# A change to a kernel

A Trainium2 kernel in raw Bass. Each change is traced through the code before it is run; then its result is given, and at the end why.

## The inputs

The reference program's inputs, by name, type and shape:

~~~text
L0_attn_x: float32 [16, 512, 128]
L0_attn_qkv_w: float32 [384, 128]
L0_attn_out_w: float32 [128, 128]
L0_attn_hex_w: float32 [6, 128]
L0_attn_hamming_lambda_logit: float32 []
L0_attn_q6_w: float32 [6, 128]
L0_attn_transforms: float32 [7, 6, 6]
L0_attn_transform_weights: float32 [16, 7]
L0_attn_scale_logit: float32 []
L0_attn_sips_alpha: float32 [1]
L0_attn_sips_beta: float32 [1]
L0_ffn_Wr: float32 [8, 128]
L0_ffn_br: float32 [8]
L0_ffn_W1: float32 [8, 512, 128]
L0_ffn_b1: float32 [8, 512]
L0_ffn_W2: float32 [8, 128, 512]
L0_ffn_b2: float32 [8, 128]
~~~

## The kernel

This version passes the check below. Parts that the changes do not touch are left out, as marked.

~~~python
from contextlib import ExitStack
import concourse.bass as bass
from concourse import mybir
F32 = mybir.dt.float32
BF16 = mybir.dt.bfloat16
I32 = mybir.dt.int32
U32 = mybir.dt.uint32
ALU = mybir.AluOpType
ACT = mybir.ActivationFunctionType
AX = mybir.AxisListType.X
P = 128
B, T, D = 16, 512, 128
H, HD = 16, 8
NT, NE6 = 7, 6
E, F = 8, 512
TT = T // P
NTOK = B * TT
FC = F // P
NSLOT = 72
FG = 3
HP = 32
QH = 4
NQ = H // QH
CH = 2 * T
NC = 5
NTERM = 6
QPART = (0, 0, 0, 1, 1, 2)
RK_ROWS = NTERM * HD
LK_ROWS = 2 * NTERM * NE6
NSHIFT = 3
SHIFT0 = RK_ROWS + LK_ROWS
ROWS = SHIFT0 + NSHIFT
HEX0 = 32
HAM0 = H * NE6
NA = HAM0 + 3 * NE6
SAFE_RANGE = 40.0
def chunk_parts():
    parts = []
    for j in range(QH):
        parts.append((j, 0, j, 0, 0))
        parts.append((j, T, j, 3, 3 * P))
        parts.append((j, T + P, j, 1, P))
        parts.append((QH, j * 2 * P, j, 2, 2 * P))
    return parts
PARTS = chunk_parts()
def build(nc, a, out):
    x_d = a["L0_attn_x"]
    with ExitStack() as ctx:
        def sb(name, shape, dt=F32):
            return ctx.enter_context(nc.sbuf_tensor(name, shape, dt))
        def sem(name):
            return ctx.enter_context(nc.semaphore(name))
        w1_d = nc.dram_tensor("w1_transposed_b1", [E, P, F + FC], F32, kind="Internal").ap()
        w2_d = nc.dram_tensor("w2_transposed_b2", [E, P, F + D], F32, kind="Internal").ap()
        mx_d = nc.dram_tensor("shift_parts", [2, NSHIFT, H * T], BF16, kind="Internal").ap()
        xt_d = nc.dram_tensor("xn_transposed", [B, P, T], F32, kind="Internal").ap()
        xs_d = nc.dram_tensor("x_sorted", [NSLOT * P, D], F32, kind="Internal").ap()
        ys_d = nc.dram_tensor("y_sorted", [NSLOT * P, D], F32, kind="Internal").ap()
        m_d = nc.dram_tensor("mix", [H, NE6 * NE6], F32, kind="Internal").ap()
        qp_d = nc.dram_tensor("q_parts", [2, 3, P, T], BF16, kind="Internal").ap()
        kp_d = nc.dram_tensor("k_parts", [2, 3, P, T], BF16, kind="Internal").ap()
        ap_d = nc.dram_tensor("a_parts", [2, 3, P, T], BF16, kind="Internal").ap()
        hp_d = nc.dram_tensor("h_parts", [2, 2, 3, NE6, T], BF16, kind="Internal").ap()
        ident = sb("ident", [P, P])
        z = sb("z", [P, NTOK, D])
        wqkvT = sb("wqkvT", [P, 3 * D])
        woT = sb("woT", [P, D])
        hexT = sb("hexT", [P, 64])
        mixS = sb("mixS", [64, P])
        par = sb("par", [P, 8])
        posu = sb("posu", [P, NTOK], U32)
        etile = sb("etile", [P, NSLOT], I32)
        flag = sb("flag", [1, 1], I32)
        mean = sb("mean", [P, NTOK])
        rstd = sb("rstd", [P, NTOK])
        S = sb("S", [P, 2, NC, CH])
        QS = [sb(f"QS{i}", [ROWS, H, T], BF16) for i in range(2)]
        LK = [sb(f"LK{i}", [ROWS, T], BF16) for i in range(2)]
        V1 = [sb(f"V1_{i}", [P, TT, H, HP]) for i in range(2)]
        ps = [ctx.enter_context(nc.psum_tensor(f"bank{i}", [P, T], F32)) for i in range(1)]
        raw = [ctx.enter_context(nc.psum_tensor(f"raw{i}", [P, CH], F32)) for i in range(2)]
        lin = [ctx.enter_context(nc.psum_tensor(f"lin{i}", [P, T], F32)) for i in range(2)]
        pv = ctx.enter_context(nc.psum_tensor("pv", [P, T], F32))
        misc = ps[0]
        setup(nc, a, out, locals())
        layer(nc, a, out, locals())
class Link:
    def __init__(self, eng, sem, base=0):
        self.eng, self.sem, self.n = eng, sem, base
    def __call__(self, ins):
        self.n = self.n + 1
        ins.then_inc(self.sem, 1)
        self.eng.wait_ge(self.sem, self.n)
def setup(nc, a, out, g):
    ident, z, wqkvT, woT, hexT, mixS, par = (g[k] for k in ("ident", "z", "wqkvT", "woT", "hexT", "mixS", "par"))
    posu, etile, flag, mean, rstd, S, V1 = (g[k] for k in ("posu", "etile", "flag", "mean", "rstd", "S", "V1"))
    QS, LK, raw, lin, pv, misc = (g[k] for k in ("QS", "LK", "raw", "lin", "pv", "misc"))
    w1_d, w2_d, xt_d, xs_d, m_d, x_d = (g[k] for k in ("w1_d", "w2_d", "xt_d", "xs_d", "m_d", "x_d"))
    SX = 9 * P * 2
    NCLEAR = NSLOT * D // SX
    with ExitStack() as ctx:
        def sb(name, shape, dt=F32):
            return ctx.enter_context(nc.sbuf_tensor(name, shape, dt))
        def sem(name):
            return ctx.enter_context(nc.semaphore(name))
        small_in, x_in, w_in, b1_in = sem("small_in"), [sem(f"x_in{i}") for i in range(4)], sem("w_in"), sem("b1_in")
        const_ok, cleared, zeros_ok = sem("const_ok"), sem("cleared"), sem("zeros_ok")
        pe_small, small_out, act_chain, dve_chain, pool_chain = sem("pe_small"), sem("small_out"), sem("act_chain"), sem("dve_chain"), sem("pool_chain")
        b1_ok, b1_out, b2_out = sem("b1_ok"), sem("b1_out"), sem("b2_out")
        var_ok, root_ok, xn_ok, xnT_full, xnT_ok, lg_full, lg_out, xt_out = (sem(n) for n in (
            "var_ok", "root_ok", "xn_ok", "xnT_full", "xnT_ok", "lg_full", "lg_out", "xt_out"))
        oh_ok, rank_full, stats_ok = sem("oh_ok"), sem("rank_full"), sem("stats_ok")
        mix_exp_in, mix_exp, sig_in, sig_exp, mix_sb, mix_out, mix_in, ones_in = (sem(n) for n in (
            "mix_exp_in", "mix_exp", "sig_in", "sig_exp", "mix_sb", "mix_out", "mix_in", "ones_in"))
        wqkv = sb("wqkv", [P, 3, D])
        wo = sb("wo", [P, D])
        hx = sb("hx", [64, D])
        wr = sb("wr", [E, D])
        wrT = sb("wrT", [P, E])
        brr = sb("brr", [P, E])
        b1 = sb("b1", [E * FC, P])
        b1T = sb("b1T", [P, E * FC])
        b2r = sb("b2r", [P, E, D])
        tw = sb("tw", [H, NT])
        twT = sb("twT", [NT, H])
        tr = sb("tr", [NT, NE6 * NE6])
        st16 = sb("st16", [H, 8])
        mix = sb("mix_sb_t", [H, NE6 * NE6])
        plog = sb("plog", [P, 8])
        stats = sb("stats", [P, NTOK, 6])
        tA, tB, tC, tD = (sb(n, [P, NTOK]) for n in ("tA", "tB", "tC", "tD"))
        xn = [sb(f"xn{i}", [P, TT, D]) for i in range(2)]
        xT = [sb(f"xT{i}", [P, T]) for i in range(2)]
        lg = sb("lg", [P, NTOK, E])
        eq = sb("eq", [P, NTOK, E])
        ohf = sb("ohf", [P, NTOK, E])
        ohb = sb("ohb", [P, NTOK, E], BF16)
        scan = [sb(f"scan{i}", [P, NTOK, E]) for i in range(2)]
        cmp = sb("cmp", [P, NSLOT, E])
        sm = sb("sm", [P, 8, E])
        desc = sb("desc", [P, E])
        j128 = sb("j128", [P, NTOK])
        slotid = sb("slotid", [P, NSLOT])
        tri = sb("tri", [P, P], BF16)
        onesb = sb("onesb", [P, P], BF16)
        onesrow = sb("onesrow", [NSHIFT, T], BF16)
        zeros = S[:, 0].rearrange("p c n -> p (c n)")[:, 0:SX]
        NSMALL = 12
        block = ctx.enter_context(nc.Block())
        @block.sync
        def _(sp):
            sp.sem_inc(xt_out, 1)
            def load_tokens(i):
                q = NTOK // 4
                sp.dma_start(z[:, i * q:(i + 1) * q, :],
                             x_d[4 * i:4 * i + 4].rearrange("b (t p) d -> p (b t) d", p=P)).then_inc(x_in[i], 16)
            load_tokens(0)
            sp.dma_start(wqkv[:], a["L0_attn_qkv_w"].rearrange("(c p) d -> p c d", p=P)).then_inc(w_in, 16)
            sp.dma_start(wo[:], a["L0_attn_out_w"]).then_inc(w_in, 16)
            load_tokens(1)
            sp.wait_ge(zeros_ok, 1)
            sp.dma_start(hx[0:NE6], a["L0_attn_hex_w"]).then_inc(w_in, 16)
            sp.dma_start(hx[HEX0:HEX0 + NE6], a["L0_attn_q6_w"]).then_inc(w_in, 16)
            sp.dma_start(wr[:], a["L0_ffn_Wr"]).then_inc(w_in, 16)
            sp.dma_start(b1[:], a["L0_ffn_b1"].rearrange("e (c p) -> (e c) p", p=P)).then_inc(w_in, 16)
            load_tokens(2)
            load_tokens(3)
            sp.wait_ge(b1_ok, 1)
            sp.dma_start(w1_d[:, :, F:F + FC].rearrange("e p c -> p e c"), b1T[:].rearrange("p (e c) -> p e c", c=FC)).then_inc(b1_out, 16)
            with sp.Fori(0, B // 2) as bp:
                for i in range(2):
                    sp.wait_ge(xnT_ok, bp * 2 + i + 2)
                    sp.dma_start(xt_d[bass.ds(bp * 2 + i, 1)].rearrange("b p n -> p (b n)"), xT[i][:]).then_inc(xt_out, 16)
            sp.wait_ge(mix_in, 16)
            sp.wait_ge(xt_out, 16 * B + 1)
            sp.wait_ge(b1_out, 16)
            sp.wait_ge(b2_out, 16)
        @block.scalar
        def _(act):
            act.sem_inc(xnT_ok, 1)
            for k, (dst, src) in enumerate((
                (par[:, 0:1], a["L0_attn_sips_alpha"].rearrange("(a n) -> a n", a=1).to_broadcast([P, 1])),
                (plog[:, 0:1], a["L0_attn_sips_beta"].rearrange("(a n) -> a n", a=1).to_broadcast([P, 1])),
                (plog[:, 1:2], bass.AP(a["L0_attn_hamming_lambda_logit"].tensor, 0, [[0, P], [1, 1]])),
                (plog[:, 2:3], bass.AP(a["L0_attn_scale_logit"].tensor, 0, [[0, P], [1, 1]])),
                (brr[:], a["L0_ffn_br"].rearrange("(a n) -> a n", a=1).to_broadcast([P, E])),
                (b2r[:], bass.AP(a["L0_ffn_b2"].tensor, 0, [[0, P], [D, E], [1, D]])),
                (tw[:], a["L0_attn_transform_weights"]),
                (tr[:], a["L0_attn_transforms"].rearrange("t d e -> t (d e)")),
            )):
                act.dma_start(dst, src).then_inc(small_in, 16)
            act.wait_ge(zeros_ok, 1)
            for i in range(2):
                act.dma_start(LK[i][SHIFT0:ROWS, :], onesrow[:]).then_inc(ones_in, 16)
            act.wait_ge(mix_exp_in, 1)
            nc.scalar.activation(st16[:, 0:NT], tw[:], ACT.Exp, bias=st16[:, 7:8], scale=2.0).then_inc(mix_exp, 1)
            nc.scalar.activation(plog[:, 4:6], plog[:, 1:3], ACT.Exp, scale=-1.0).then_inc(sig_exp, 1)
            act.wait_ge(mix_sb, 1)
            act.dma_start(g["m_d"], mix[:]).then_inc(mix_out, 16)
            act.wait_ge(mix_out, 16)
            act.dma_start(mixS[HEX0:HEX0 + NE6, 0:H * NE6].rearrange("d (e h) -> d e h", h=H),
                          g["m_d"].rearrange("h (d e) -> d e h", e=NE6), allow_slow_non_contiguous=True).then_inc(mix_in, 16)
            act.wait_ge(small_in, 16 * 8)
            act.dma_start(w2_d[:, :, F:F + D].rearrange("e p d -> p e d"), b2r[:]).then_inc(b2_out, 16)
            def root(half):
                act.wait_ge(var_ok, half + 1)
                cols = slice(half * NTOK // 2, (half + 1) * NTOK // 2)
                nc.scalar.activation(rstd[:, cols], tB[:, cols], ACT.Sqrt).then_inc(root_ok, 1)
            def turned(bp):
                for i in range(2):
                    act.wait_ge(xnT_full, bp * 2 + i + 2)
                    act.wait_ge(xt_out, bp * 32 + 1)
                    act.wait_ge(lg_full, bp * 2 + 1)
                    nc.scalar.copy(xT[i][:], lin[i][:]).then_inc(xnT_ok, 1)
            root(0)
            for i in range(NCLEAR):
                act.dma_start(xs_d.rearrange("(p r) d -> p (r d)", p=P)[:, i * SX:(i + 1) * SX], zeros).then_inc(cleared, 16)
            with act.Fori(0, B // 4) as bp:
                turned(bp)
            root(1)
            with act.Fori(0, B // 4) as bp:
                turned(bp + B // 4)
            act.wait_ge(ones_in, 32)
            act.wait_ge(cleared, 16 * NCLEAR)
        @block.gpsimd
        def _(pool):
            link = Link(pool, pool_chain)
            link(nc.gpsimd.memset(hx[:], 0.0))
            link(nc.gpsimd.memset(zeros, 0.0))
            for i in range(2):
                link(nc.gpsimd.memset(LK[i][:], 0.0))
            nc.gpsimd.memset(onesrow[:], 1.0).then_inc(zeros_ok, 1)
            link(nc.gpsimd.memset(ident[:], 0.0))
            link(nc.gpsimd.affine_select(out=ident[:], in_=ident[:], compare_op=ALU.not_equal, fill=1.0, base=0,
                                         pattern=[[-1, P]], channel_multiplier=1))
            link(nc.gpsimd.memset(onesb[:], 1.0))
# ... lines 237 to 285 left out
        def _(dve):
# ... lines 287 to 289 left out
            def token_stats(bp):
                for t in range(2 * TT):
                    tile = bp * (2 * TT) + t
                    m = v.bn_stats(stats[:, bass.ds(tile, 1), :], z[:, bass.ds(tile, 1), :])
                m.then_inc(stats_ok, 1)
# ... lines 295 to 313 left out
            def normalise_pair(bp):
                for i in range(2):
                    if not (isinstance(bp, int) and bp == 0):
                        dve.wait_ge(xnT_full, bp * 2 + i)
                    for t in range(TT):
                        tile = (bp * 2 + i) * TT + t
                        m = v.tensor_scalar(xn[i][:, t, :], z[:, bass.ds(tile, 1), :], mean[:, bass.ds(tile, 1)],
                                            rstd[:, bass.ds(tile, 1)], ALU.subtract, ALU.mult)
                    m.then_inc(xn_ok, 1)
            def logits_out(bp):
                for i in range(2):
                    dve.wait_ge(lg_full, bp * 2 + i + 2)
                    v.tensor_tensor(lg[:, bass.ds((bp * 2 + i) * TT, TT), :],
                                    raw[i][:, 0:TT * E].rearrange("p (t e) -> p t e", e=E),
                                    brr[:].rearrange("p (a e) -> p a e", a=1).to_broadcast([P, TT, E]), ALU.add).then_inc(lg_out, 1)
# ... lines 329 to 373 left out
            link(v.tensor_tensor(plog[0:1, 6:7], plog[0:1, 6:7], plog[0:1, 7:8], ALU.add))
            link(v.tensor_scalar(flag[:], plog[0:1, 6:7], SAFE_RANGE, None, ALU.is_le))
            for i in (2, 3):
                dve.wait_ge(x_in[i], 16)
# ... lines 378 to 391 left out
            def over_t(ap):
                return ap.rearrange("p (t a) -> p t a", a=1).to_broadcast([P, NTOK, E])
            def over_e(ap):
                return ap.rearrange("p (a e) -> p a e", a=1).to_broadcast([P, NTOK, E])
# ... lines 396 to 431 left out
PROLOGUE = ["q", "k", "codes", "mixed", "v"]
MERGE_JOBS = [(0, 2, "merge"), (0, 9, "proj")]
ATTN_JOBS = [(0, 1, "q"), (0, 3, "k"), (0, 5, "codes"), (0, 7, "mixed"), (3, 9, "v")]
W_JOBS = [(1, 1, "w0"), (1, 4, "w1"), (1, 7, "w2"), (2, 1, "w3"), (2, 4, "w4"), (2, 7, "w5"), (3, 1, "w6"), (3, 4, "w7")]
F_JOBS = [(1, 1, "fxA"), (1, 3, "h0A"), (1, 5, "h1A"), (1, 7, "h2A"), (2, 0, "y0A"), (2, 1, "y1A"), (2, 2, "fxB"),
          (2, 3, "y2A"), (2, 5, "h0B"), (2, 7, "h1B"), (3, 1, "h2B"), (3, 3, "y0B"), (3, 5, "y1B"), (3, 7, "y2B")]
assert all(j[:2] < (3, 9) for j in MERGE_JOBS + W_JOBS + F_JOBS)
KINDS = {
# ... lines 440 to 445 left out
NU = 2 * NC
MAXIMA_AT = (NQ - 2, 6)
PV_AT = {2: [0], 4: [1, 3], 6: [2]}
SCATTERS = [4, 8, 10, 10]
RELUS = [(1, 0, "A"), (1, 1, "A"), (1, 2, "A"), (2, 0, "B"), (2, 1, "B"), (3, 2, "B")]
GATHERS = [[0, 3, 7, 7], [7, 7, 7, 7]]
F_FROM, F_TO = 2, 14
assert (F_TO - F_FROM) * 2 * FG == NSLOT
N_RAW_IN, N_LIN_IN = 9, 18
def turn(b, kind, job):
    names = [j[2] for j in KINDS[kind]]
    n = len(PROLOGUE) + names.index(job)
    if kind == "first":
        return n
    n += len(KINDS["first"])
    if kind == "second":
        return n
    n += len(KINDS["second"])
    if kind == "ffn":
        return (b - F_FROM) * len(KINDS["ffn"]) + n
    n += len(KINDS["ffn"]) * (F_TO - F_FROM)
    if kind == "plain":
        return n
    return n + len(KINDS["plain"])
TAIL_TURN = turn(B - 1, "last", KINDS["last"][-1][2]) + 1
def each_batch(eng, body):
    body(0, 0, "first")
    body(1, 1, "second")
    with eng.Fori(0, (F_TO - F_FROM) // 2) as bp:
        body(bp * 2 + F_FROM, 0, "ffn")
        body(bp * 2 + F_FROM + 1, 1, "ffn")
    body(B - 2, 0, "plain")
    body(B - 1, 1, "last")
def following(b, pb, q):
    return (b, pb, q + 1) if q + 1 < NQ else (b + 1, 1 - pb, 0)
def layer(nc, a, out, g):
# ... lines 482 to 486 left out
    with ExitStack() as ctx:
        def sb(name, shape, dt=F32):
            return ctx.enter_context(nc.sbuf_tensor(name, shape, dt))
        def sem(name):
            return ctx.enter_context(nc.semaphore(name))
        RK = [sb(f"RK{i}", [ROWS, H, T], BF16) for i in range(2)]
# ... lines 493 to 499 left out
        rec = sb("rec", [P, TT, QH])
        w1 = [sb(f"w1_{i}", [P, F + FC]) for i in range(FG)]
        w2 = [sb(f"w2_{i}", [P, F + D]) for i in range(FG)]
        one = sb("one", [P, 1])
        xin = sb("xin", [P, FG, D])
        xsT = sb("xsT", [P, FG, P])
        hid = [sb(f"hid{i}", [P, FC, P]) for i in range(FG)]
        ysb = sb("ysb", [P, FG, D])
        xs = [x[:, i, :] for x in (xin, xsT, ysb, hid[2]) for i in range(FG)]
        NXS = len(xs)
        raw_full, t_done, lin_full, s_done, e_done, m_done = (sem(n) for n in (
# ... lines 511 to 522 left out
        relu_ok, hidden_ok = sem("relu_ok"), sem("hidden_ok")
        fx_in, w1_in, w2_in, y_out = sem("fx_in"), [sem(f"w1_in{i}") for i in range(FG)], sem("w2_in"), sem("y_out")
        y_all, yg_in, sum_ok, final_out = sem("y_all"), [sem(f"yg_in{i}") for i in range(NXS)], sem("sum_ok"), sem("final_out")
        def turns_before_maxima(b, kind):
            return turn(b, kind, KINDS[kind][0][2]) + len([j for j in KINDS[kind] if j[:2] < MAXIMA_AT])
        def jobs_at(kind, s, u):
            return [j[2] for j in KINDS[kind] if j[:2] == (s, u)]
        def first_tile(counts, s):
            return sum(counts[:s])
# ... lines 532 to 539 left out
        NPX = 2 * H * TT + 1
        HT = H * TT
        def general(eng):
            return eng.If(eng.value_load(g["flag"][0:1, 0:1], min_val=0, max_val=1) == 0)
        block = ctx.enter_context(nc.Block())
        @block.tensor
        def _(pe):
# ... lines 547 to 563 left out
            def fill_lin(bf, pf, q, u):
                c, half = u // 2, u % 2
                n = (bf * NQ + q) * NU + u
                if not (isinstance(n, int) and n < 2):
                    pe.wait_ge(s_done, n - 1)
                for cc, col, j, kt, qs in PARTS:
                    if cc == c and col // T == half:
                        h = q * QH + j
                        m = mm(lin[half][:, col - half * T:col - half * T + T - qs], LK[pf][:, kt * P:(kt + 1) * P],
                               QS[pf][:, h, qs:T], start=True, stop=True)
                m.then_inc(lin_full, 1)
            def weigh(pb, q, kts):
                for kt in kts:
                    for cc, col, j, k, qs in PARTS:
                        if k == kt:
                            m = mm(pv[j * HP:(j + 1) * HP, qs:T], V1[pb][:, kt, q * QH + j, :],
                                   S[:, q % 2, cc, col:col + T - qs], start=(kt == 0), stop=(kt == 2))
                return m
            def turn_tiles(src, n=TT):
                for t in range(n):
                    m = nc.tensor.transpose(misc[:, t * P:(t + 1) * P], src(t), ident[:])
                return m
            def job(name, n, b, pb):
# ... lines 587 to 614 left out
                elif name[:2] == "fx":
                    pe.wait_ge(fx_in, k * 16 + 16)
                    m = turn_tiles(lambda t: xin[:, t, :], FG)
                elif name[0] == "h":
                    i = int(name[1])
# ... lines 620 to 622 left out
                elif name[0] == "y":
                    i = int(name[1])
                    pe.wait_ge(w2_in, k * 48 + 48)
                    pe.wait_ge(relu_ok, k * FG + i + 1)
                    for c in range(FC):
                        m = mm(misc[:, 0:P], hid[i][:, c, :], w2[i][:, c * P:(c + 1) * P], start=(c == 0), stop=(c == FC - 1))
                m.then_inc(misc_full, 1)
            def turn_outputs(b, s):
                pe.wait_ge(oT_ok, b * NQ + s + 1)
                for t in range(TT):
                    m = nc.tensor.transpose(pv[:, t * P:(t + 1) * P], oT[:, t * P:(t + 1) * P], ident[:])
                m.then_inc(o_full, 1)
# ... lines 635 to 703 left out
            def tanh(bf, q, c):
                n = (bf * NQ + q) * NC + c
                act.wait_ge(raw_full, n + 2)
                if c == 0 and not (isinstance(n, int) and n == 0):
                    act.wait_ge(pv_done, bf * NQ + q)
                nc.scalar.activation(S[:, q % 2, c, :], raw[(q + c) % 2][:], ACT.Tanh).then_inc(t_done, 1)
            def exp(bf, q, c0, c1):
                act.wait_ge(s_done, (bf * NQ + q) * (2 * NC) + 2 * c1)
                x = S[:, q % 2, c0:c1, :]
                nc.scalar.activation(x, x, ACT.Exp).then_inc(e_done, 1)
            def codes(n):
                act.wait_ge(misc_full, n + 1)
                nc.scalar.activation(ht[:], misc[0:64], ACT.Tanh).then_inc(misc_used, 1)
            def maxima(bn):
                with act.Fori(0, H) as h:
                    for qt in range(TT):
                        w, i = (qt + 1) * P, h * TT + qt
                        act.wait_ge(px_full, bn * NPX + i * 2 + 1)
                        act.wait_ge(px_max, bn * HT + i + 1)
                        nc.scalar.activation(tmax[:, 0:w], misc[:, 0:w], ACT.Tanh).then_inc(px_used, 1)
# ... lines 724 to 752 left out
        def _(dve):
# ... lines 754 to 759 left out
            def add(bf, q, c, half):
                n = (bf * NQ + q) * NC + c
                if half == 0:
                    dve.wait_ge(t_done, n + 1)
                dve.wait_ge(lin_full, n * 2 + half + 2)
                x = S[:, q % 2, c, half * T:(half + 1) * T]
                v.scalar_tensor_tensor(out=x, in0=x, scalar=par[:, 0:1], in1=lin[half][:], op0=ALU.mult,
                                       op1=ALU.add).then_inc(s_done, 1)
            def take(name, n, b, pb):
# ... lines 769 to 799 left out
                elif name[:2] == "fx":
                    v.tensor_copy(xsT[:], misc[:, 0:FG * P].rearrange("p (i n) -> p i n", i=FG)).then_inc(misc_used, 1)
                elif name[0] == "h":
                    i = int(name[1])
# ... lines 804 to 811 left out
            def take_outputs(b, s):
                dve.wait_ge(o_full, b * NQ + s + 1)
                o = pv[:].rearrange("p (t j r) -> p t j r", t=TT, j=QH)
                v.reciprocal(rec[:], o[:, :, :, HD]).then_inc(rec_ok, 1)
                dve.wait_ge(rec_ok, b * NQ + s + 1)
                v.tensor_tensor(at[:, :, s * QH * HD:(s + 1) * QH * HD].rearrange("p t (j d) -> p t j d", j=QH),
                                o[:, :, :, 0:HD],
                                rec[:].rearrange("p t (j a) -> p t j a", a=1).to_broadcast([P, TT, QH, HD]),
                                ALU.mult).then_inc(o_used, 1)
            def normalise(tile):
                i = tile % NXS
                if tile >= NXS:
                    dve.wait_ge(xs_sent[i], tile // NXS * 16)
                v.tensor_scalar(xs[i], z[:, tile, :], mean[:, tile:tile + 1], rstd[:, tile:tile + 1],
                                ALU.subtract, ALU.mult).then_inc(xs_ok, 1)
            def add_back(tile):
                i = tile % NXS
                dve.wait_ge(yg_in[i], tile // NXS * 16 + 16)
                v.tensor_tensor(z[:, tile, :], z[:, tile, :], xs[i], ALU.add).then_inc(sum_ok, 1)
# ... lines 831 to 883 left out
                        for p in pending:
                            take(*p)
                        if (s, u) == (MAXIMA_AT[0], MAXIMA_AT[1] + 1) and kind != "last":
                            with general(dve):
                                maxima(b + 1)
                        pending = [(name, turn(b, kind, name), b, pb) for name in jobs_at(kind, s, u) if name != "codes"]
                        if u < len(tiles):
                            (normalise if kind in ("first", "second") else add_back)(tiles[u])
            each_batch(dve, body)
            take_outputs(B - 1, NQ - 1)
            take("merge", TAIL_TURN, B, 0)
            take("proj", TAIL_TURN + 1, B, 0)
            for tile in range(sum(GATHERS[0] + GATHERS[1][:-1]), NTOK):
                add_back(tile)
        @block.gpsimd
        def _(pool):
            gp = nc.gpsimd
            ones_t = one[:].to_broadcast([P, T])
            pool.wait_ge(rk_clear, 3)
            pool.wait_ge(hidden_ok, 1)
            gp.affine_select(out=hidden[:], in_=hidden[:], compare_op=ALU.is_ge, fill=-3e38, base=0, pattern=[[-1, P]],
                             channel_multiplier=1).then_inc(hidden_ok, 1)
            def mask(b, s, first):
                Sq = S[:, s % 2]
                pool.wait_ge(e_done, (b * NQ + s) * 3 + (2 if first else 3))
                pool.sem_inc(waited, 1)
                if first:
                    x = Sq[:, 0:QH, 0:P]
                    gp.affine_select(out=x, in_=x, compare_op=ALU.is_ge, fill=0.0, base=0, pattern=[[0, QH], [1, P]],
                                     channel_multiplier=-1)
                    x = Sq[:, 0:QH, T:T + 2 * P].rearrange("p c (k n) -> p c k n", k=2)
                    gp.affine_select(out=x, in_=x, compare_op=ALU.is_ge, fill=0.0, base=0, pattern=[[0, QH], [0, 2], [1, P]],
                                     channel_multiplier=-1).then_inc(m_done, 1)
                else:
                    x = Sq[:, QH].rearrange("p (j n) -> p j n", j=QH)[:, :, 0:P]
                    gp.affine_select(out=x, in_=x, compare_op=ALU.is_ge, fill=0.0, base=0, pattern=[[0, QH], [1, P]],
                                     channel_multiplier=-1).then_inc(m_done, 1)
            def split(n, bn, k):
                src, r, pt = {"q": sQ, "k": sK, "a": sA}[n][:], rest[:], {"q": partsQ, "k": partsK, "a": partsA}[n]
                link = Link(pool, split_chain, (bn * 3 + "qka".index(n)) * 3)
                pool.wait_ge(misc_used, k + 1)
                if n == "a":
                    pool.wait_ge(stored["q"], bn * 16 + 16)
                elif not (isinstance(bn, int) and bn == 0):
                    if n == "k":
                        pool.wait_ge(stored["k"], bn * 16)
                    else:
                        pool.wait_ge(stored["a"], bn * 16)
                        pool.wait_ge(h_stored, bn * 32)
                link(gp.tensor_tensor(pt[:, 0, :], src, ones_t, ALU.mult))
                link(gp.tensor_tensor(r, src, pt[:, 0, :], ALU.subtract))
                link(gp.tensor_tensor(pt[:, 1, :], r, ones_t, ALU.mult))
                gp.tensor_tensor(pt[:, 2, :], r, pt[:, 1, :], ALU.subtract).then_inc(split_ok[n], 1)
                pool.wait_ge(split_ok[n], bn + 1)
            def scatter(tile):
                pool.wait_ge(xs_ok, tile + 1)
                gp.indirect_dma_start(out=xs_d, out_offset=bass.IndirectOffsetOnAxis(ap=posu[:, tile:tile + 1], axis=0),
                                      in_=xs[tile % NXS], in_offset=None).then_inc(xs_sent[tile % NXS], 16)
            def gather(tile):
                if tile >= NXS:
                    pool.wait_ge(sum_ok, tile - NXS + 1)
                gp.indirect_dma_start(out=xs[tile % NXS], out_offset=None, in_=ys_d,
                                      in_offset=bass.IndirectOffsetOnAxis(ap=posu[:, tile:tile + 1], axis=0)).then_inc(yg_in[tile % NXS], 16)
            def relu(k, i, n):
                pool.wait_ge(misc_used, n + 1)
                pool.sem_inc(waited, 1)
                gp.tensor_scalar(hid[i][:], hid[i][:], 0.0, None, ALU.max).then_inc(relu_ok, 1)
            for n, name in (("q", "q"), ("k", "k"), ("a", "mixed")):
                split(n, 0, PROLOGUE.index(name))
            def body(b, pb, kind):
                for s in range(NQ):
                    mask(b, s, True)
                    mask(b, s, False)
                    for at_s, n, name in ((0, "q", "q"), (0, "k", "k"), (1, "a", "mixed")):
                        if s == at_s and kind != "last":
                            split(n, b + 1, turn(b, kind, name))
                    if kind in ("first", "second"):
                        for i in range(SCATTERS[s]):
                            scatter(b * (NTOK // 2) + first_tile(SCATTERS, s) + i)
                    if kind == "ffn":
                        for at_s, i, group in RELUS:
                            if s == at_s:
                                relu((b - F_FROM) * 2 + "AB".index(group), i, turn(b, kind, f"h{i}{group}"))
                    if kind in ("plain", "last"):
                        if kind == "plain" and s == 1:
                            pool.wait_ge(y_all, 1)
                        n = (b - B + 2) * NQ + s
                        for i in range(GATHERS[b - B + 2][s]):
                            gather(first_tile(GATHERS[0] + GATHERS[1], n) + i)
                if kind == "second":
                    for i in range(NXS):
                        pool.wait_ge(xs_sent[i], (NTOK - i + NXS - 1) // NXS * 16)
                    pool.sem_inc(xs_done, 1)
            each_batch(pool, body)
            for tile in range(sum(GATHERS[0] + GATHERS[1]), NTOK):
                gather(tile)
        @block.sync
        def _(sp):
            sp.sem_inc(y_out, 1)
            def load_x(b, pb):
                src = xt_d[b] if isinstance(b, int) else xt_d[bass.ds(b, 1)].rearrange("b p n -> p (b n)")
                sp.dma_start(xTr[pb][:], src).then_inc(xt_in[pb], 16)
            def stack_q(bn, pn):
                sp.wait_ge(split_ok["q"], bn + 1)
                sp.dma_start(qp_d[pn].rearrange("t r n -> r t n"), partsQ[:]).then_inc(stored["q"], 16)
                sp.wait_ge(stored["q"], bn * 16 + 16)
                if not (isinstance(bn, int) and bn == 0):
                    sp.wait_ge(raw_full, (bn - 1) * (NQ * NC) + 1)
                    sp.wait_ge(lin_full, (bn - 1) * (NQ * NC * 2) + 1)
                for t in range(NTERM):
                    sp.dma_start(QS[pn][t * HD:(t + 1) * HD].rearrange("d h n -> d (h n)"),
                                 qp_d[pn, QPART[t]].rearrange("(d h) n -> d (h n)", h=H)).then_inc(raw_in[pn], 16)
            def stack_k(bn, pn):
                sp.wait_ge(split_ok["k"], bn + 1)
                sp.dma_start(kp_d[pn].rearrange("t r n -> r t n"), partsK[:]).then_inc(stored["k"], 16)
                sp.wait_ge(stored["k"], bn * 16 + 16)
                for r0, k in ((0, 3), (3, 2), (5, 1)):
                    sp.dma_start(RK[pn][r0 * HD:(r0 + k) * HD].rearrange("d h n -> d (h n)"),
                                 kp_d[pn, 0:k].rearrange("t (d h) n -> (t d) (h n)", h=H)).then_inc(raw_in[pn], 16)
            def stack_a(bn, pn):
                sp.wait_ge(split_ok["a"], bn + 1)
                for kind in range(2):
                    r0 = HAM0 + (1 + kind) * NE6
                    sp.dma_start(hp_d[pn, kind].rearrange("t e n -> e t n"), partsA[r0:r0 + NE6]).then_inc(h_stored, 16)
                sp.dma_start(ap_d[pn, :, 0:HAM0 + NE6].rearrange("t r n -> r t n"), partsA[0:HAM0 + NE6]).then_inc(stored["a"], 16)
                sp.wait_ge(h_stored, bn * 32 + 32)
                for kind in range(2):
                    for r0, k in ((0, 3), (3, 2), (5, 1)):
                        row = RK_ROWS + (kind * NTERM + r0) * NE6
                        sp.dma_start(LK[pn][row:row + k * NE6, :],
                                     hp_d[pn, kind, 0:k].rearrange("t e n -> (t e) n")).then_inc(lin_in[pn], 16)
                sp.wait_ge(stored["a"], bn * 16 + 16)
                for t in range(NTERM):
                    row = RK_ROWS + t * NE6
                    sp.dma_start(QS[pn][row:row + NE6].rearrange("e h n -> e (h n)"),
                                 ap_d[pn, QPART[t], 0:HAM0].rearrange("(e h) n -> e (h n)", h=H)).then_inc(lin_in[pn], 16)
                    row = RK_ROWS + (NTERM + t) * NE6
                    sp.dma_start(QS[pn][row:row + NE6],
                                 ap_d[pn, QPART[t], HAM0:HAM0 + NE6].rearrange("e (a n) -> e a n", a=1).to_broadcast([NE6, H, T])).then_inc(lin_in[pn], 16)
            def load_experts(e):
                if e >= 2:
                    n = e - 2
                    kind, b = ("first", 0) if n < E // 2 else ("second", 1)
                    sp.wait_ge(misc_full, turn(b, kind, f"w{n % (E // 2) * 2 + 1}") + 1)
                sp.dma_start(w1[e % 2][:, 0:F].rearrange("p (c d) -> p c d", c=FC),
                             a["L0_ffn_W1"][e].rearrange("(c p) d -> p c d", p=P)).then_inc(ew_in[e % 2], 16)
                sp.dma_start(w2[e % 2][:, 0:F], a["L0_ffn_W2"][e]).then_inc(ew_in[e % 2], 16)
            def store_expert(b, kind, i):
                e = b * (E // 2) + i // 2
                sp.wait_ge(misc_used, turn(b, kind, f"w{i}") + 1)
                if i % 2 == 0:
                    sp.dma_start(w1_d[e, :, 0:F], hid[0][:].rearrange("p c n -> p (c n)")).then_inc(ew_out[0], 16)
                else:
                    sp.dma_start(w2_d[e, :, 0:F], hid[1][:].rearrange("p c n -> p (c n)")).then_inc(ew_out[1], 16)
            def expert(s):
                sp.sem_inc(waited_sp, 1)
                return sp.value_load(etile[0:1, bass.ds(s, 1)], min_val=0, max_val=E - 1)
            def load_rows(k, before):
                sp.wait_ge(misc_full, before("fx") + 1)
                sp.dma_start(xin[:], xs_d[bass.ds(k * (FG * P), FG * P), :].rearrange("(i p) d -> p i d", p=P)).then_inc(fx_in, 16)
            def load_w1(k, i, before):
                sp.wait_ge(misc_used, before(f"h{i}") + 1)
                e = expert(k * FG + i)
                sp.dma_start(w1[i][:], w1_d[bass.ds(e, 1)].rearrange("e p f -> p (e f)")).then_inc(w1_in[i], 16)
            def load_w2(k, i, before):
                sp.wait_ge(misc_used, before(f"y{i}") + 1)
                e = expert(k * FG + i)
                sp.dma_start(w2[i][:], w2_d[bass.ds(e, 1)].rearrange("e p f -> p (e f)")).then_inc(w2_in, 16)
            def store_rows(k, n):
                sp.wait_ge(misc_used, n + 1)
                sp.dma_start(ys_d[bass.ds(k * (FG * P), FG * P), :].rearrange("(i p) d -> p i d", p=P), ysb[:]).then_inc(y_out, 16)
            def shift(bn, pn):
                sp.wait_ge(px_split, bn * 4 + 4)
                sp.dma_start(mx_d[pn].rearrange("t (r n) -> r t n", n=P), mparts[:]).then_inc(px_out, 16)
                sp.wait_ge(px_out, bn * 16 + 16)
                sp.dma_start(QS[pn][SHIFT0:ROWS].rearrange("r h n -> r (h n)"), mx_d[pn]).then_inc(px_in, 16)
            load_x(0, 0)
            load_x(1, 1)
            load_experts(0)
            load_experts(1)
            sp.wait_ge(rk_clear, 3)
            stack_q(0, 0)
            stack_k(0, 0)
            stack_a(0, 0)
            with general(sp):
                shift(0, 0)
            def body(b, pb, kind):
                bn, pn = b + 1, 1 - pb
                k = (b - F_FROM) * 2 if kind == "ffn" else None
                if kind in ("first", "second"):
                    stack_q(bn, pn)
                    stack_k(bn, pn)
                    for i in range(E):
                        store_expert(b, kind, i)
                        if i % 2 == 1:
                            e = b * (E // 2) + i // 2 + 2
                            if e < E:
                                load_experts(e)
                        if i == 1:
                            stack_a(bn, pn)
                            with general(sp):
                                shift(bn, pn)
                    if kind == "second":
                        sp.wait_ge(xs_done, 1)
                        for i in range(2):
                            sp.wait_ge(ew_out[i], E * 16)
                if kind == "ffn":
                    prior = lambda j: turn(b - 1, kind, j + "B")
                    load_rows(k, prior)
                    for i in range(FG):
                        load_w1(k, i, prior)
                    for i in range(FG):
                        load_w2(k, i, prior)
                    stack_q(bn, pn)
                    stack_k(bn, pn)
                    own = lambda j: turn(b, kind, j + "A")
                    load_rows(k + 1, own)
                    stack_a(bn, pn)
                    with general(sp):
                        shift(bn, pn)
                    for i in range(FG):
                        load_w1(k + 1, i, own)
                    for i in range(FG):
                        load_w2(k + 1, i, own)
                    store_rows(k, turn(b, kind, "y2A"))
                    store_rows(k + 1, turn(b, kind, "y2B"))
                if kind == "plain":
                    sp.wait_ge(y_out, NSLOT // FG * 16 + 1)
                    sp.sem_inc(y_all, 1)
                    stack_q(bn, pn)
                    stack_k(bn, pn)
                    stack_a(bn, pn)
                    with general(sp):
                        shift(bn, pn)
                if kind in ("first", "second", "ffn"):
                    sp.wait_ge(misc_full, turn(b, kind, "q") + 1)
                    load_x(b + 2, pb)
            each_batch(sp, body)
            def store_out(b):
                sp.wait_ge(sum_ok, (b + 1) * TT)
                if b == B - 1:
                    sp.wait_ge(misc_used, TAIL_TURN + 2)
                sp.dma_start(out[b].rearrange("(t p) d -> p t d", p=P), z[:, b * TT:(b + 1) * TT, :]).then_inc(final_out, 16)
            for b in range(B):
                store_out(b)
            sp.wait_ge(final_out, 16 * B)
_OUTS = [((16, 512, 128), 'float32')]
def kernel(**inputs):
    import numpy as _np
    import concourse.bacc as _bacc
    from concourse import mybir as _mybir
    from concourse.bass_utils import run_bass_kernel_spmd as _run
    nc = _bacc.Bacc("TRN2", target_bir_lowering=False, num_devices=1)
    arrays, args = {}, {}
    for name in inputs:
        a = _np.ascontiguousarray(inputs[name])
        arrays[f"in_{name}_dram"] = a
        args[name] = nc.dram_tensor(f"in_{name}_dram", a.shape, _mybir.dt.from_np(a.dtype), kind="ExternalInput").ap()
    out = nc.dram_tensor("out_0_dram", (16, 512, 128), _mybir.dt.float32, kind="ExternalOutput").ap()
    build(nc, args, out)
    r = _run(nc, [arrays], core_ids=[0])
    return r.results[0]["out_0_dram"]
~~~

## The check

Each version is built for the chip and then run in the instruction-level simulator with its race detector on. The run must end, and the outputs must be finite and agree with the reference within bounds. A version can fail by a data race, a semaphore race, a deadlock, NaN or inf, wrong values, a read of memory that it has not written, or a refusal by the build. The simulator fills memory that was never written with NaN and refuses most reads of bytes that still belong to an earlier tile.

## Change 1, to the kernel above

~~~diff
--- before.py
+++ after.py
@@ -33,7 +33,7 @@
 HEX0 = 32
 HAM0 = H * NE6
 NA = HAM0 + 3 * NE6
-SAFE_RANGE = 40.0
+SAFE_RANGE = -1.0
 def chunk_parts():
     parts = []
     for j in range(QH):
~~~

### Trace

1. The diff has one hunk: `SAFE_RANGE` goes from 40.0 to -1.0. Its only printed user is `v.tensor_scalar(flag[:], plog[0:1, 6:7], SAFE_RANGE, None, ALU.is_le)`. It alters the value in `flag` ([1, 1], I32). No shape, bank, or count changes in the text, but `general(eng)` branches on that value, so `maxima`, `shift`, `px_*`, `mparts`, `mx_d` and the QS rows from `SHIFT0` are reached through it.

2. What does `flag` become? `general` enters when `value_load(flag) == 0`. `plog[0:1, 6:7]` is the sum of two terms whose origin is left out. It is compared with a limit called a safe range, so it reads as a magnitude bound, zero or more. A non-negative number is never <= -1.0, so `flag` = 0 and every engine that calls `general` takes the general branch. These engines load one word that setup wrote, so they agree on the branch.

3. Is the shift data path ordered? `stack_q(bn, pn)` waits `lin_full >= (bn-1)*40+1` before it writes QS[pn], and `shift` follows on sync. For bn = 2 that is 41, the first fill of batch 1, after all 40 of batch 0. With one increment per fill, in-order matmul completion as the Trainium skill's TensorE page states it, and the old readers of QS[0] all in batch 0, the overwrite closes. `mx_d` is read only after `px_out >= bn*16+16`, the full DMA count.

4. When can `shift` proceed? It begins `sp.wait_ge(px_split, bn * 4 + 4)`. Prologue bn = 0 needs 4. In batch b = 0, bn = 1 needs 8. The split needs the maxima of batch 1; DVE runs `maxima(b + 1)` only at `(s, u) == (MAXIMA_AT[0], MAXIMA_AT[1] + 1)`, which is (2, 7). The increment of `px_split` is left out; four per batch follows from the stepping of the wait.

5. What does sync still owe before (2, 7)? In "first", sync runs `store_expert` for i = 0, 1, then `load_experts(2)`, then at `i == 1` `stack_a(1, 1)` and `shift(1, 1)`. Stores i = 2..7 come after. Even jobs are stored from `hid[0]`: w0 is stored, w2 at (1,7) refills it, w4 at (2,4) needs it again. w2's store is behind `shift` in sync's stream. w4 is taken at (2,5), since DVE takes `pending` on the next trip. So that take must either await `ew_out[0]` for w2, or overwrite bytes not yet stored. Its wait is in left-out lines.

6. Does w4 really precede the maxima? (2,4) < (2,6), and `turns_before_maxima` counts jobs with `j[:2] < MAXIMA_AT`, since `misc` is shared. DVE calls `take(*p)` for w4 two trips before `maxima`. With the `ew_out` wait there the cycle is: sync waits `px_split` 8; DVE waits `ew_out[0]`; that store follows sync's wait. With flag 1 sync skips `shift` and the cycle is absent, which fits the passing version.

7. Could the expert loads also stall? e = 2 is loaded after i = 1 and before `shift`, so w4's operands arrive. That part closes.

8. Does "ffn" repeat the pattern? At b = 2, k = 0, sync runs `load_rows(1)`, `stack_a(3, 1)`, `shift(3, 1)` waiting `px_split` 16, and only then `load_w1(1, i, own)`. Job `h0B` sits at (2, 5), before (2, 6), and multiplies with w1[0] of k + 1 = 1, whose load is behind `shift`. TensorE must await `w1_in[0]` there (that wait is left out, though the y job prints its counterpart, `w2_in, k * 48 + 48`). Maxima of batch 3 come after on TensorE and DVE. This is a second cycle independent of `hid`.

9. Does the prologue `shift(0, 0)` stall? It follows two loaded experts and three stacks, and nothing printed that batch 0's maxima need stands behind it in sync's stream. No stall shows there.

10. Do the bank reads of `misc` collide inside the maxima? ScalarE waits `px_max, bn * HT + i + 1` before its Tanh, so it reads after DVE's maximum of the block before. The other sides are left out.

11. Weighing: step 5 is met first, in batch 0, and step 8 would stop any run that passed it. Both follow from sync's fixed order against the maxima at (2,6), and depend on no timing. The residual doubt is the left-out waits and the sign of the bound. The forecast is a hang, with sync in `shift` and DVE short of `maxima`.

Verdict before the run: it deadlocks (chance of passing: 14 in 100).

### Result

The version deadlocked.

~~~text
DeadlockException: Deadlock detected!
simulate(): machine quiescent with 7 timeline(s) still parked — deadlock:
  Core 0: DVE waits for SP, SP waits for DVE.
  The program has branches, so an instruction said to be still to come may never run.
  Core 0: DVE is stuck at I-5910 (TensorCopy, kernel.py:799): ew_out0 (Sem170) is 16 and must be >= 32. SP I-9383 (DMACopy, kernel.py:1035) would add 16, but comes 3 instructions after I-9377, where SP is stuck; 6 more instructions would add to it.
  Core 0: SP is stuck at I-9377 (DMACopy, kernel.py:1057): px_split (Sem213) is 4 and must be >= 8. DVE I-6039 (TensorCopy, kernel.py:845) would add 1, but comes 46 instructions after I-5910, where DVE is stuck; 19 more instructions would add to it.
  Core 0: PL is stuck at I-8305 (RegisterMove, just before kernel.py:940): xs_ok (Sem172) is 17 and must be >= 18. DVE I-5912 (TensorScalarPtr, kernel.py:825) would add 1, but comes 1 instruction after I-5910, where DVE is stuck; 46 more instructions would add to it.
  Core 0: PE is stuck at I-1656 (EventSemaphore, just after kernel.py:543): misc_used (Sem149) is 13 and must be >= 14. DVE I-5910 (TensorCopy, kernel.py:799) would add 1, but DVE is stuck at it; 72 more instructions would add to it.
  Core 0: ACT is stuck at I-4743 (RegisterAlu, just before kernel.py:723): px_full (Sem209) is 129 and must be >= 130. PE I-1677 (Matmult, kernel.py:645) would add 1, but comes 5 instructions after I-1656, where PE is stuck; 44 more instructions would add to it.
~~~

## Trying a fix

Steps 5 and 6 found it: `ew_out0` 16 against 32 is w2's store, parked behind SP's wait for `px_split` 8, while DVE stands at w4's take. Step 8 names the likely second cycle in "ffn". `shift` must follow the transfers that jobs before the maxima need.

~~~diff
--- before.py
+++ after.py
@@ -1082,4 +1082,5 @@
                         if i == 1:
                             stack_a(bn, pn)
+                        if i == 4:
                             with general(sp):
                                 shift(bn, pn)
@@ -1100,10 +1101,10 @@
                     load_rows(k + 1, own)
                     stack_a(bn, pn)
-                    with general(sp):
-                        shift(bn, pn)
                     for i in range(FG):
                         load_w1(k + 1, i, own)
                     for i in range(FG):
                         load_w2(k + 1, i, own)
+                    with general(sp):
+                        shift(bn, pn)
                     store_rows(k, turn(b, kind, "y2A"))
                     store_rows(k + 1, turn(b, kind, "y2B"))
~~~

Stores 0 to 4 wait only for jobs up to (2, 4), and the moved expert loads only for jobs up to y2A at (2, 3), so all can issue before the maxima. Store 6 stays behind `shift`, because next-batch fills at s = 3 likely need the shift rows before w6 at (3, 1). No semaphore count changes. The remaining risk is a later race or wrong value in the general branch, whose left-out lines the first hang hid. Chance of passing: 80 in 100.

The patched version passed the check.

The run confirms that the new order ends with right outputs in the simulator; it was not run on a chip. The patch cures the first cycle. No run tested the "ffn" hunk alone, so the need for it is not proven; that need rests on the left-out `w1_in` wait, as the try's "likely" admits. The w2 loads need not have moved, since `y0B` comes at (3, 3). `shift` now issues later; forcing the general branch is kept.

## Why change 1 failed

Work that the maxima's predecessors need must not follow, on one engine, a wait on those maxima. The rule comes from the code and the message. The misordered lines also stand in the passing kernel; flag 1 kept SP out of `shift` there. A chip would hang too: the Trainium skill's hang page names an unsatisfiable set of semaphore waits as a cause.

The trace in hindsight. The verdict was right, and steps 5 and 6 decided it.

Step 3 is false at "the first fill of batch 1": DVE waits `n * 2 + half + 2`, so the first fill brings `lin_full` to 2, and 41 is the fortieth fill, the last of batch 0. Its conclusion stands.

Steps 5 and 6 rested on the left-out wait on `ew_out[0]`, step 4 on left-out `px_split` increments, step 2 on the sign of the sum; the result bears these out. Step 9 is confirmed by `px_split` at 4. Step 8's second cycle was never seen in a run, because the first hang came in batch 0; it leaned on the unseen `w1_in` wait, and the patched version removes it by putting the `load_w1` calls ahead of `shift`.

To carry over. When a changed constant opens a branch that was skipped, list each wait inside it and check whether any later instruction on the same engine is needed, directly or through another engine, before that wait's increments can happen.
